# A change to a kernel

A Trainium2 kernel in raw Bass. Each change is traced through the code before it is run; then its result is given, and at the end why.

## The inputs

The reference program's inputs, by name, type and shape:

~~~text
x: float32 [128, 128, 384]
adj: bool [128, 128, 128]
L0_gnn_Wq: float32 [384, 384]
L0_gnn_bq: float32 [384]
L0_gnn_Wk: float32 [384, 384]
L0_gnn_bk: float32 [384]
L0_gnn_Wv: float32 [384, 384]
L0_gnn_bv: float32 [384]
L0_gnn_Wf: float32 [384, 384]
L0_gnn_bf: float32 [384]
L1_gnn_Wq: float32 [384, 384]
L1_gnn_bq: float32 [384]
L1_gnn_Wk: float32 [384, 384]
L1_gnn_bk: float32 [384]
L1_gnn_Wv: float32 [384, 384]
L1_gnn_bv: float32 [384]
L1_gnn_Wf: float32 [384, 384]
L1_gnn_bf: float32 [384]
~~~

## The kernel

This version passes the check below. Parts that the changes do not touch are left out, as marked.

~~~python
from contextlib import ExitStack
import numpy as np
import concourse.bass as bass
from concourse import mybir
F32 = mybir.dt.float32
F16 = mybir.dt.float16
U8 = mybir.dt.uint8
I32 = mybir.dt.int32
ALU = mybir.AluOpType
ACT = mybir.ActivationFunctionType
AX_X = mybir.AxisListType.X
P = 128
EPS = 1e-5
NEG = 9000000000000000.0
LAYERS = 2
def build(nc, x, adj, layers, out):
    GRAPHS, NODES, H = x.shape
    HEADS = 6
    DH = H // HEADS
    KT = H // P
    PER = 4
    TOK = PER * NODES
    GROUPS = GRAPHS // PER
    PAIRS = HEADS // 2
    assert NODES == P and GROUPS % 2 == 0
    HS = 4.0
    PROJ_TOP = 2.0 ** 12
    OUT_TOP = 2.0 ** 8
    LEAST = 2.0 ** -20
    FIRST, LAST = -1, LAYERS * GROUPS
    AHEAD = 4
    X_BUFFERS = 7
    CONSTS = 4
    CHUNKS = 2 * KT
    SQ = 32
    QUADS = P // SQ
    RUN = KT * SQ
    P_RUN = HEADS * SQ
    PIECES = (((0, 1), (2, 3)), ((4, 5), (6, 7, 8)), ((9, 10), (11, 12)), ((13, 14), (15, 16, 17)))
    QK_BANKS = 2
    def exists(t):
        return 0 <= t <= LAST - 1
    def unit_no(t):
        return min(t, LAST)
    def layer_of(t):
        return 0 if t < AHEAD else 1 if t >= LAST - AHEAD else (t - AHEAD + 1) % 2
# ... lines 47 to 52 left out
    def first_layer_slot(group):
        return group if group < AHEAD else 2 * group - AHEAD + 1
    def chunks_done(i, part):
        return [p // KT for p in PIECES[i][part] if p % KT == KT - 1]
    def unit_count(t, each=1, plus=0):
        return each * unit_no(t) + plus
    def group_count(t, each=1, plus=0):
        return each * group_of(t) + plus
    def adj_count(t):
        return 16 * (unit_no(t) // 2 + 1)
    def x_count(group):
        return 16 * (group // X_BUFFERS + 1)
    def wait(eng, sem, value):
        if value > 0:
            eng.wait_ge(sem, value)
    def graph_at(t, i, steps):
        return t + (i + steps) // PER, (i + steps) % PER
    def pair_at(t, i):
        return [] if i % 2 else [graph_at(t, i, -4), graph_at(t, i, -3)]
    A, B = LAST - 2, LAST - 1
    SPARE = [(GROUPS - AHEAD - 1 - k) % X_BUFFERS for k in range(2)]
    def over_slots(slot):
        for t in range(1, A):
            slot(t)
    with ExitStack() as ctx:
        def sb(name, shape, dt):
            return ctx.enter_context(nc.sbuf_tensor(name, shape, dt))
        def bank(name):
            return ctx.enter_context(nc.psum_tensor(name, [P, 512], F32))
        def sem(name):
            return ctx.enter_context(nc.semaphore(name))
        NAMES = ("q", "k", "v", "f")
        w_raw = [[sb(f"w{n}_raw{l}", [P, KT, H], F32) for n in NAMES] for l in range(LAYERS)]
        w_hi = [[sb(f"w{n}_hi{l}", [P, KT, H], F16) for n in NAMES] for l in range(LAYERS)]
        w_lo = [[sb(f"w{n}_lo{l}", [P, KT, H], F16) for n in NAMES] for l in range(LAYERS)]
        bias_rows = [sb(f"bias_rows{l}", [3 * KT, P], F32) for l in range(LAYERS)]
        bias_raw = [sb(f"bias_raw{l}", [P, 3 * KT], F32) for l in range(LAYERS)]
        qk_bias_raw = [bias_raw[l][:, 0:2 * KT].rearrange("p (j c) -> p j c", j=2) for l in range(LAYERS)]
        v_bias_raw = [bias_raw[l][:, 2 * KT:3 * KT] for l in range(LAYERS)]
# ... lines 92 to 123 left out
        h_moved = [sb(f"h_moved{k}", [P, QUADS, RUN], F32) for k in range(2)]
        p_blocks = [sb(f"p_blocks{k}", [P, QUADS, P_RUN], F32) for k in range(2)]
        p_moved = [sb(f"p_moved{k}", [P, QUADS, P_RUN], F32) for k in range(2)]
        v_bias_wide = x_tile[X_BUFFERS - 1][:, 0, :].rearrange("p (c k) -> p c k", c=KT)
        f_bias_raw = x_tile[X_BUFFERS - 1][0:1, 1, :]
        h_dram = nc.dram_tensor("h_dram", (PER, QUADS, SQ, QUADS, RUN), F32, kind="Internal").ap()
        p_dram = nc.dram_tensor("p_dram", (PER, QUADS, SQ, QUADS, P_RUN), F32, kind="Internal").ap()
        ht_hi = [sb(f"ht_hi{b}", [P, KT, TOK], F16) for b in range(2)]
        ht_lo = [sb(f"ht_lo{b}", [P, KT, TOK], F16) for b in range(2)]
        qk_hi = [sb(f"qk_hi{b}", [P, 2 * KT, TOK], F16) for b in range(2)]
        qk_lo = [sb(f"qk_lo{b}", [P, 2 * KT, TOK], F16) for b in range(2)]
        v = [sb(f"v{b}", [P, PER, H], F32) for b in range(2)]
        probs = [sb(f"probs{k}", [P, HEADS, NODES], F32) for k in range(2)]
        row_min = [sb(f"row_min{k}", [P, HEADS], F32) for k in range(2)]
        row_sum = [sb(f"row_sum{k}", [P, HEADS], F32) for k in range(2)]
        row_rcp = [sb(f"row_rcp{k}", [P, HEADS], F32) for k in range(2)]
        ct_hi = [sb(f"ct_hi{k}", [P, KT, NODES], F16) for k in range(2)]
        ct_lo = [sb(f"ct_lo{k}", [P, KT, NODES], F16) for k in range(2)]
        ps_scores = [bank(f"ps_scores{k}") for k in range(4)]
        ps_shared = [bank("ps_shared0"), bank("ps_shared1")]
        ps_qk = [bank(f"ps_qk{k}") for k in range(QK_BANKS)]
        CAST_ORDER = (2, 0, 1, 3)
# ... lines 146 to 165 left out
        weights_set = sem("weights_set")
# ... lines 167 to 179 left out
        h_blocked = sem("h_blocked")
        h_kept = [sem(f"h_kept{i}") for i in range(PER)]
        h_back = [sem(f"h_back{i}") for i in range(PER)]
        ht_hi_set = sem("ht_hi_set")
        ht_set = sem("ht_set")
        v_projected = sem("v_projected")
        v_set = sem("v_set")
        qk_projected = sem("qk_projected")
        qk_hi_set = sem("qk_hi_set")
        qk_set = sem("qk_set")
        scored = sem("scored")
        masked = sem("masked")
        exp_done = sem("exp_done")
        rcp_ready = sem("rcp_ready")
        probs_ready = sem("probs_ready")
        p_blocked = sem("p_blocked")
        p_kept = [sem(f"p_kept{i}") for i in range(PER)]
        p_back = [sem(f"p_back{i}") for i in range(PER)]
        ctx_summed = sem("ctx_summed")
        ct_hi_set = sem("ct_hi_set")
        ct_set = sem("ct_set")
        out_summed = sem("out_summed")
        out_added = sem("out_added")
        stored = [sem(f"stored{i}") for i in range(PER)]
        def x_of(t):
            return x_tile[group_of(t) % X_BUFFERS]
        def probs_of(t, i):
# ... lines 207 to 209 left out
            return probs[i % 2][:, :, :]
        def score_bank(i, odd):
            return ps_scores[2 * (i % 2) + odd]
        def ctx_bank(i):
            return ps_shared[i % 2]
        def out_bank(i):
            return ps_shared[i % 2]
        def v_bank(t, i):
            return ps_qk[i % 2] if t == B else ps_shared[1] if t == 1 else ps_shared[1 - i % 2]
        def small_bank(l):
            return (ps_scores[3], ps_shared[0])[l]
        def first_bank(i):
            return (ps_qk[0], ps_qk[1], ps_scores[0], ps_scores[1])[i]
        def sum_bank(l):
            return (ps_scores[2], ps_shared[0])[l]
        ps_value = small_bank(0)
        def moved_in_order(tile):
            return tile[:, :, :].rearrange("p a (c k) -> p c a k", c=KT)
        def in_order(view):
            return view.rearrange("p c (a k) -> p c a k", a=QUADS)
# ... lines 230 to 233 left out
        def _(sp):
# ... lines 235 to 243 left out
            def load_adj(t):
# ... lines 245 to 247 left out
                sp.dma_start(adj_u8[unit_no(t) % 2][:, :, :],
                             adj[first:first + PER, :, :].rearrange("b q k -> q b k")
                             ).then_inc(adj_loaded[unit_no(t) % 2], 16)
            def load_biases(l):
                for j, b in enumerate(("bq", "bk", "bv")):
# ... lines 253 to 257 left out
            def load_out_bias(l):
                wait(sp, out_bias_summed, l)
                sp.dma_start(f_bias_raw[:, :], layers[l]["bf"].rearrange("(a n) -> a n", a=1)).then_inc(f_loaded, 16)
            def keep_blocks(t, i, blocked, blocks, dram, kept, back):
                wait(sp, back[i], unit_count(t, 16 * QUADS))
                wait(sp, blocked, unit_count(t, PER, i + 1))
                sp.dma_start(dram[i, :, :, :, :].rearrange("a r b n -> (a r) b n"), blocks[i % 2][:, :, :]
                             ).then_inc(kept[i], 16)
            def bring_back(t, i, dram, moved, kept, back, taken):
                wait(sp, taken, unit_count(t, PER, i - 1))
                wait(sp, kept[i], unit_count(t, 16, 16))
                for quad in range(QUADS):
                    sp.dma_start(moved[i % 2][quad * SQ:(quad + 1) * SQ, :, :],
                                 dram[i, :, :, quad, :].rearrange("a r n -> r a n")).then_inc(back[i], 16)
            def keep_probs(t, i):
                keep_blocks(t, i, p_blocked, p_blocks, p_dram, p_kept, p_back)
            def bring_probs(t, i):
                bring_back(t, i, p_dram, p_moved, p_kept, p_back, ctx_summed)
            def keep_h(t, i):
                keep_blocks(t - 1, i, h_blocked, h_blocks, h_dram, h_kept, h_back)
            def bring_h(t, i):
                bring_back(t - 1, i, h_dram, h_moved, h_kept, h_back, ht_set)
            def store(t, i):
                graph = group_count(t, PER, i)
                sp.wait_ge(out_added, unit_count(t, PER, i + 1))
                sp.dma_start(out[graph:graph + 1, :, :].rearrange("b n d -> n (b d)"),
                             x_of(t)[:, i, :]).then_inc(stored[i], 16)
            def slot(t):
                for i in range(PER):
                    pu, pi = graph_at(t, i, -2)
                    hu, hi = graph_at(t, i, 9)
                    su, si = graph_at(t, i, -5)
                    if exists(pu):
                        keep_probs(pu, pi)
                    if exists(hu):
                        keep_h(hu, hi)
                    if exists(su) and layer_of(su) == 1:
                        store(su, si)
                    if i == 0 and exists(t + 2):
                        load_adj(t + 2)
                    if exists(t + 4) and layer_of(t + 4) == 0:
                        load_x(t + 4, i)
                    if exists(pu):
                        bring_probs(pu, pi)
                    if exists(hu):
                        bring_h(hu, hi)
            def last_units():
                keep_probs(A - 1, 2)
                store(A - 2, 3)
                keep_probs(A - 1, 3)
                bring_probs(A - 1, 2)
                bring_probs(A - 1, 3)
                keep_probs(A, 0)
                keep_probs(A, 1)
                bring_probs(A, 0)
                bring_probs(A, 1)
                store(A - 1, 0)
                store(A - 1, 1)
                store(A - 1, 2)
                keep_probs(A, 2)
                keep_probs(A, 3)
                store(A - 1, 3)
                bring_probs(A, 2)
                bring_probs(A, 3)
                keep_probs(B, 0)
                store(A, 0)
                store(A, 1)
                keep_probs(B, 1)
                bring_probs(B, 0)
                bring_probs(B, 1)
                keep_probs(B, 2)
                keep_probs(B, 3)
                bring_probs(B, 2)
                bring_probs(B, 3)
                store(A, 2)
                store(A, 3)
                store(B, 0)
                store(B, 1)
                store(B, 2)
                store(B, 3)
# ... lines 338 to 395 left out
        def _(pool):
# ... lines 397 to 407 left out
            def add_out_bias(t, i):
                l = layer_of(t)
                xs = x_of(t)[:, i, :]
                pool.wait_ge(h_ready, unit_count(t, PER, i + 1))
                if unit_no(t) <= AHEAD and i == 0:
                    pool.wait_ge(out_bias_set, l + 1)
                nc.gpsimd.tensor_tensor(xs, xs, out_bias[l][:, :], ALU.add).then_inc(res_ready, 1)
            def scale_probs(t, i):
                pool.wait_ge(rcp_ready, unit_count(t, PER, i + 1))
                nc.gpsimd.tensor_tensor(probs_of(t, i), probs_of(t, i),
                                        row_rcp[i % 2][:, :].rearrange("p (a o) -> p a o", o=1)
                                        .to_broadcast([P, HEADS, NODES]), ALU.mult).then_inc(probs_ready, 1)
            def h_lo(t, i):
                b, rows = unit_no(t) % 2, slice(i * NODES, (i + 1) * NODES)
                pool.wait_ge(ht_hi_set, unit_count(t, PER, i + 1))
                nc.gpsimd.tensor_tensor(in_order(ht_lo[b][:, :, rows]), moved_in_order(h_moved[i % 2]),
                                        in_order(ht_hi[b][:, :, rows]), ALU.subtract).then_inc(ht_set, 1)
            def slot(t):
                for i in range(PER):
                    nu, ni = graph_at(t, i, 10)
                    hu, hi = graph_at(t, i, 8)
                    pu, pi = graph_at(t, i, -1)
                    if exists(nu):
                        norm(nu, ni)
                    if exists(t + 1):
                        add_out_bias(t + 1, i)
                    if exists(pu):
                        scale_probs(pu, pi)
                    if exists(hu):
                        h_lo(hu, hi)
            def last_units():
                add_out_bias(B, 0)
                add_out_bias(B, 1)
                add_out_bias(B, 2)
                scale_probs(A - 1, 3)
                scale_probs(A, 0)
                scale_probs(A, 1)
                add_out_bias(B, 3)
                scale_probs(A, 2)
                scale_probs(A, 3)
                scale_probs(B, 0)
                scale_probs(B, 1)
                scale_probs(B, 2)
                scale_probs(B, 3)
            nc.gpsimd.memset(minus_half[:, :], -0.5).then_inc(consts_set, 1)
            nc.gpsimd.memset(ones[:, :], 1.0).then_inc(consts_set, 1)
            nc.gpsimd.memset(ident[:, :], 0.0).then_inc(consts_set, 1)
# ... lines 455 to 489 left out
        def _(pe):
# ... lines 491 to 526 left out
            def turn_first(i):
                pe.wait_ge(h_ready, i + 1)
                for c in range(KT):
                    mm = pe.transpose(first_bank(i)[:, c * P:(c + 1) * P], h[i % 2][:, c * P:(c + 1) * P], ident[:, :])
                mm.then_inc(first_turned, 1)
            def h_split(t, graphs):
                if t == 0:
                    pe.wait_ge(first_set, graphs)
                else:
                    pe.wait_ge(ht_set, unit_count(t - 1, PER, graphs))
            def project_v(t, i):
                b, l = unit_no(t) % 2, layer_of(t)
                h_split(t, i + 1)
                if unit_no(t) <= AHEAD and i == 0:
                    pe.wait_ge(weights_set, 4 * l + CAST_ORDER.index(2) + 1)
                cu, ci = graph_at(t, i, -7)
                ou, oi = graph_at(t, i, -9)
                if t == B:
                    pe.wait_ge(qk_set, unit_count(B, CHUNKS, CHUNKS - 1 + min(i, 1)))
                    if i >= 2:
                        pe.wait_ge(v_set, unit_count(t, PER, i - 1))
                elif t == 1:
                    pe.wait_ge(v_set, unit_count(t, PER, i if i else -1))
                elif i % 2 == 0 and exists(cu):
                    pe.wait_ge(ct_set, unit_count(cu, PER, ci + 1))
                elif i % 2 and exists(ou):
                    pe.wait_ge(out_added, unit_count(ou, PER, oi + 1))
                else:
                    wait(pe, v_set, unit_count(t, PER, i - 1))
                rows = slice(i * NODES, (i + 1) * NODES)
                for c in range(KT):
                    mm = three(v_bank(t, i)[:, 0:H], ht_hi[b][:, c, rows], ht_lo[b][:, c, rows], w_hi[l][2][:, c, :],
                               w_lo[l][2][:, c, :], c == 0, c == KT - 1)
                mm.then_inc(v_projected, 1)
            def project_qk(t, piece):
                b, l = unit_no(t) % 2, layer_of(t)
                chunk, c = piece // KT, piece % KT
                if piece == 0:
                    h_split(t, PER)
                if c == 0 and chunk % KT == 0 and unit_no(t) <= AHEAD:
                    pe.wait_ge(weights_set, 4 * l + CAST_ORDER.index(chunk // KT) + 1)
                if c == 0:
                    wait(pe, qk_set, unit_count(t, CHUNKS, chunk - QK_BANKS + 1))
                which, cols = chunk // KT, slice((chunk % KT) * P, (chunk % KT + 1) * P)
                mm = three(ps_qk[chunk % QK_BANKS][:, :], w_hi[l][which][:, c, cols],
                           w_lo[l][which][:, c, cols], ht_hi[b][:, c, :], ht_lo[b][:, c, :], c == 0, c == KT - 1)
                if c == KT - 1:
                    mm.then_inc(qk_projected, 1)
            def apply_probs(t, i):
                b = unit_no(t) % 2
                vu, vi = graph_at(t, i, 7)
                if t == 0 and i < 2:
                    pe.wait_ge(v_set, unit_count(1, PER, PER))
                    pe.wait_ge(largest_taken, LAYERS)
                    pe.wait_ge(out_bias_set, LAYERS)
                elif i % 2 == 0 and vu < B:
                    pe.wait_ge(v_set, unit_count(vu, PER, vi + 1))
                else:
                    pe.wait_ge(out_added, unit_count(t, PER, i - 1))
                    pe.wait_ge(v_set, unit_count(t, PER, i + 1))
                pe.wait_ge(p_back[i], unit_count(t, 16 * QUADS, 16 * QUADS))
                turned = p_moved[i % 2][:, :, :].rearrange("p a (s k) -> p s a k", s=HEADS)
                for c in range(PAIRS):
                    for odd in range(2):
                        hd = 2 * c + odd
                        mm = pe.matmul(ctx_bank(i)[odd * DH:(odd + 1) * DH, c * P:(c + 1) * P],
                                       v[b][:, i, hd * DH:(hd + 1) * DH], turned[:, odd * PAIRS + c, :, :],
                                       start=True, stop=True)
                mm.then_inc(ctx_summed, 1)
            def score(t, i):
                b = unit_no(t) % 2
                if i == 0:
                    pe.wait_ge(qk_set, unit_count(t, CHUNKS, CHUNKS))
                if (t, i) == (0, 0):
                    pe.wait_ge(scales_set, 1)
                    pe.wait_ge(out_bias_set, 1)
                wait(pe, masked, unit_count(t, PER, i - 1))
                cols = slice(i * NODES, (i + 1) * NODES)
                for c in range(PAIRS):
                    for q, k, first, last in ((qk_hi, qk_hi, True, False), (qk_hi, qk_lo, False, False),
                                              (qk_lo, qk_hi, False, True)):
                        for odd in range(2):
                            rows = slice(odd * DH, (odd + 1) * DH)
                            mm = pe.matmul(score_bank(i, odd)[:, c * P:(c + 1) * P], q[b][rows, c, cols],
                                           k[b][rows, KT + c, cols], start=first, stop=last)
                mm.then_inc(scored, 1)
            def output(t, i):
                l = layer_of(t)
                vu, vi = graph_at(t, i, 7)
                if i % 2 and vu < B:
                    pe.wait_ge(v_set, unit_count(vu, PER, vi + 1))
                pe.wait_ge(ct_set, unit_count(t, PER, i + 1))
                if unit_no(t) <= AHEAD and i == 0:
                    pe.wait_ge(weights_set, 4 * l + CAST_ORDER.index(3) + 1)
                for c in range(KT):
                    mm = three(out_bank(i)[:, 0:H], ct_hi[i % 2][:, c, :], ct_lo[i % 2][:, c, :], w_hi[l][3][:, c, :],
                               w_lo[l][3][:, c, :], c == 0, c == KT - 1)
                mm.then_inc(out_summed, 1)
            def slot(t):
                for i in range(PER):
                    ou, oi = graph_at(t, i, -4)
                    if exists(t) and i % 2 == 0:
                        score(t, i)
                        score(t, i + 1)
                    for pu, pi in pair_at(t, i):
                        if exists(pu):
                            apply_probs(pu, pi)
                    if exists(t + 1):
                        for piece in PIECES[i][0] + PIECES[i][1]:
                            project_qk(t + 1, piece)
                    if exists(t + 1):
                        project_v(t + 1, i)
                    if exists(ou):
                        output(ou, oi)
            def last_units():
                score(A, 0)
                project_qk(B, 0)
                score(A, 1)
                score(A, 2)
                for piece in range(1, 6):
                    project_qk(B, piece)
                apply_probs(A - 1, 0)
                apply_probs(A - 1, 1)
                score(A, 3)
                for piece in range(6, 14):
                    project_qk(B, piece)
                output(A - 1, 0)
                output(A - 1, 1)
                for piece in range(14, 16):
                    project_qk(B, piece)
                apply_probs(A - 1, 2)
                apply_probs(A - 1, 3)
                for piece in range(16, 18):
                    project_qk(B, piece)
                output(A - 1, 2)
                score(B, 0)
                score(B, 1)
                output(A - 1, 3)
                score(B, 2)
                score(B, 3)
                apply_probs(A, 0)
                apply_probs(A, 1)
                project_v(B, 0)
                output(A, 0)
                output(A, 1)
                apply_probs(A, 2)
                apply_probs(A, 3)
                project_v(B, 1)
                output(A, 2)
                output(A, 3)
                project_v(B, 2)
                apply_probs(B, 0)
                project_v(B, 3)
                apply_probs(B, 1)
                output(B, 0)
                output(B, 1)
                apply_probs(B, 2)
                apply_probs(B, 3)
                output(B, 2)
                output(B, 3)
# ... lines 687 to 731 left out
        def _(act):
# ... lines 733 to 745 left out
            def h_hi(t, i):
                b, rows = unit_no(t) % 2, slice(i * NODES, (i + 1) * NODES)
                if i == 0:
                    wait(act, qk_projected, unit_count(t - 2, CHUNKS, CHUNKS))
                if t == 0:
                    act.wait_ge(first_turned, i + 1)
                    nc.scalar.activation(ht_hi[0][:, :, rows], first_bank(i)[:, 0:H].rearrange("p (c k) -> p c k", c=KT),
                                         ACT.Copy).then_inc(ht_hi_set, 1)
                    return
                act.wait_ge(h_back[i], unit_count(t - 1, 16 * QUADS, 16 * QUADS))
                nc.scalar.activation(in_order(ht_hi[b][:, :, rows]), moved_in_order(h_moved[i % 2]), ACT.Copy
                                     ).then_inc(ht_hi_set, 1)
            def v_out(t, i):
                b = unit_no(t) % 2
                vu, vi = graph_at(t, i, -2 * PER)
                wait(act, ctx_summed, unit_count(vu, PER, vi + 1))
                act.wait_ge(v_projected, unit_count(t, PER, i + 1))
                nc.scalar.activation(v[b][:, i, :], v_bank(t, i)[:, 0:H], ACT.Copy).then_inc(v_set, 1)
            def qk_hi_out(t, chunk):
                b = unit_no(t) % 2
                if t in (0, AHEAD) and chunk == 0:
                    act.wait_ge(scales_set, layer_of(t) + 1)
                act.wait_ge(qk_projected, unit_count(t, CHUNKS, chunk + 1))
                nc.scalar.activation(qk_hi[b][:, chunk, :], ps_qk[chunk % QK_BANKS][:, :], ACT.Identity,
                                     bias=qk_bias[layer_of(t)][:, chunk // KT, chunk % KT:chunk % KT + 1]
                                     ).then_inc(qk_hi_set, 1)
            def ctx_hi(t, i):
                wait(act, out_summed, unit_count(t, PER, i - 1))
                act.wait_ge(ctx_summed, unit_count(t, PER, i + 1))
                nc.scalar.activation(ct_hi[i % 2][:, :, :], ctx_bank(i)[:, 0:H].rearrange("p (c k) -> p c k", c=KT),
                                     ACT.Copy).then_inc(ct_hi_set, 1)
            def exp(t, i):
                wait(act, rcp_ready, unit_count(t, PER, i - 1))
                act.wait_ge(masked, unit_count(t, PER, i + 1))
                tile = probs_of(t, i)
                for s in range(HEADS):
                    ins = nc.scalar.activation(tile[:, s, :], tile[:, s, :], ACT.Exp,
                                               bias=row_min[i % 2][:, s:s + 1], scale=-1.0,
                                               accum_out=row_sum[i % 2][:, s:s + 1])
                ins.then_inc(exp_done, 1)
            def make_mask(t):
                b, l = unit_no(t) % 2, layer_of(t)
                if t in (0, AHEAD):
                    act.wait_ge(scales_set, l + 1)
                act.wait_ge(adj_loaded[b], adj_count(t))
                nc.scalar.activation(mask[b][:, :, :], adj_u8[b][:, :, :], ACT.Identity,
                                     bias=mask_shift[l][:, :], scale=mask_scale[l][:, :]).then_inc(mask_set, 1)
            def slot(t):
                for i in range(PER):
                    nu, ni = graph_at(t, i, 10)
                    pu, pi = graph_at(t, i, -1)
                    hu, hi = graph_at(t, i, 8)
                    if exists(pu):
                        exp(pu, pi)
                    if t == 1:
                        weights_hi(1, CAST_ORDER[i])
                    for cu, ci in pair_at(t, i):
                        if exists(cu):
                            ctx_hi(cu, ci)
                    if exists(t + 1):
                        for chunk in chunks_done(i, 0):
                            qk_hi_out(t + 1, chunk)
                    if exists(nu):
                        relu(nu, ni)
                    if exists(hu):
                        h_hi(hu, hi)
                    if exists(t + 1):
                        if i == 2:
                            make_mask(t + 1)
                        for chunk in chunks_done(i, 1):
                            qk_hi_out(t + 1, chunk)
                        v_out(t + 1, i)
            def last_units():
                exp(A - 1, 3)
                make_mask(B)
                exp(A, 0)
                qk_hi_out(B, 0)
                qk_hi_out(B, 1)
                ctx_hi(A - 1, 0)
                exp(A, 1)
                qk_hi_out(B, 2)
                ctx_hi(A - 1, 1)
                exp(A, 2)
                qk_hi_out(B, 3)
                exp(A, 3)
                ctx_hi(A - 1, 2)
                qk_hi_out(B, 4)
                qk_hi_out(B, 5)
                ctx_hi(A - 1, 3)
                exp(B, 0)
                ctx_hi(A, 0)
                ctx_hi(A, 1)
                exp(B, 1)
                exp(B, 2)
                ctx_hi(A, 2)
                ctx_hi(A, 3)
                exp(B, 3)
                v_out(B, 0)
                v_out(B, 1)
                v_out(B, 2)
                ctx_hi(B, 0)
                ctx_hi(B, 1)
                v_out(B, 3)
                ctx_hi(B, 2)
                ctx_hi(B, 3)
# ... lines 851 to 907 left out
        def _(dve):
# ... lines 909 to 985 left out
            def statistics(t, i):
                done = unit_count(t, PER, i + 1)
                g = group_of(t)
                wait(dve, norm_ready, unit_count(t, PER, i - 1))
                if layer_of(t) == 0:
                    dve.wait_ge(x_loaded[g % X_BUFFERS][i], x_count(g))
                if layer_of(t) == 1:
                    dve.wait_ge(out_added, unit_count(first_layer_slot(g), PER, i + 1))
                xs = x_of(t)[:, i, :]
                nc.vector.bn_stats(stats[i % 2][:, :], xs).then_inc(stats_found, 1)
                wait(dve, stats_found, done)
                nc.vector.bn_aggr(mean_var[i % 2][:, :], stats[i % 2][:, :]).then_inc(mean_found, 1)
# ... lines 998 to 1000 left out
            def h_turn(t, i):
                du, di = graph_at(t, i, -2)
                if du >= 1:
                    dve.wait_ge(h_kept[di], unit_count(du - 1, 16, 16))
                wait(dve, h_ready, unit_count(t, PER, i + 1))
                turn_blocks(h_blocks[i % 2][:, :, :], h[i % 2][:, :], KT).then_inc(h_blocked, 1)
            def probs_turn(t, i):
                du, di = graph_at(t, i, -2)
                if exists(du):
                    wait(dve, p_kept[di], unit_count(du, 16, 16))
                wait(dve, probs_ready, unit_count(t, PER, i + 1))
                turn_blocks(p_blocks[i % 2][:, :, :], probs_of(t, i).rearrange("p a k -> p (a k)"), HEADS
                            ).then_inc(p_blocked, 1)
            def invert_sums(t, i):
                wait(dve, exp_done, unit_count(t, PER, i + 1))
                wait(dve, probs_ready, unit_count(t, PER, i - 1))
                nc.vector.reciprocal(row_rcp[i % 2][:, :], row_sum[i % 2][:, :]).then_inc(rcp_ready, 1)
            def ctx_lo(t, i):
                dve.wait_ge(ct_hi_set, unit_count(t, PER, i + 1))
                nc.vector.tensor_tensor(ct_lo[i % 2][:, :, :], ctx_bank(i)[:, 0:H].rearrange("p (c k) -> p c k", c=KT),
                                        ct_hi[i % 2][:, :, :], ALU.subtract).then_inc(ct_set, 1)
            def qk_lo_out(t, chunk):
                b = unit_no(t) % 2
                dve.wait_ge(qk_hi_set, unit_count(t, CHUNKS, chunk + 1))
                nc.vector.scalar_tensor_tensor(
                    out=qk_lo[b][:, chunk, :], in0=ps_qk[chunk % QK_BANKS][:, :],
                    scalar=qk_bias[layer_of(t)][:, chunk // KT, chunk % KT:chunk % KT + 1],
                    in1=qk_hi[b][:, chunk, :], op0=ALU.add, op1=ALU.subtract).then_inc(qk_set, 1)
            def mask_and_min(t, i):
                b = unit_no(t) % 2
                if i == 0:
                    wait(dve, mask_set, unit_count(t, 1, 1))
                if t < B:
                    wait(dve, p_blocked, unit_count(t, PER, i - 1))
                else:
                    for k in range(2 * (i % 2), 2 * (i % 2) + 2):
                        dve.wait_ge(stored[k], 16 * (GROUPS - AHEAD - i // 2))
                    dve.wait_ge(exp_done, unit_count(t, PER, i - 1))
                wait(dve, scored, unit_count(t, PER, i + 1))
                tile = probs_of(t, i)
                for s in range(HEADS):
                    ins = nc.vector.tensor_tensor_reduce(
                        tile[:, s, :], score_bank(i, s // PAIRS)[:, (s % PAIRS) * P:(s % PAIRS + 1) * P],
                        mask[b][:, i, :], minus_scale[layer_of(t)][:, :], 3.0e38, ALU.add, ALU.min,
                        row_min[i % 2][:, s:s + 1])
                ins.then_inc(masked, 1)
            def add_residual(t, i):
                l = layer_of(t)
                dve.wait_ge(res_ready, unit_count(t, PER, i + 1))
                dve.wait_ge(out_summed, unit_count(t, PER, i + 1))
                xs = x_of(t)[:, i, :]
                nc.vector.scalar_tensor_tensor(out=xs, in0=out_bank(i)[:, 0:H], scalar=out_scale[l][:, :], in1=xs,
                                               op0=ALU.mult, op1=ALU.add).then_inc(out_added, 1)
            def slot(t):
                for i in range(PER):
                    hu, hi = graph_at(t, i, 9)
                    ou, oi = graph_at(t, i, -5)
                    pu, pi = graph_at(t, i, -2)
                    eu, ei = graph_at(t, i, -1)
                    su, si = graph_at(t, i, 11)
                    if exists(pu):
                        probs_turn(pu, pi)
                    if exists(ou):
                        add_residual(ou, oi)
                    if exists(hu):
                        h_turn(hu, hi)
                    if exists(su):
                        statistics(su, si)
                    if exists(eu):
                        invert_sums(eu, ei)
                    if exists(t):
                        mask_and_min(t, i)
                    for cu, ci in pair_at(t, i):
                        if exists(cu):
                            ctx_lo(cu, ci)
                    if t == 1:
                        weights_lo(1, CAST_ORDER[i])
                    if exists(t + 1):
                        for chunk in chunks_done(i, 0) + chunks_done(i, 1):
                            qk_lo_out(t + 1, chunk)
            def last_units():
                probs_turn(A - 1, 2)
                add_residual(A - 2, 3)
                mask_and_min(A, 0)
                invert_sums(A - 1, 3)
                probs_turn(A - 1, 3)
                mask_and_min(A, 1)
                invert_sums(A, 0)
                qk_lo_out(B, 0)
                qk_lo_out(B, 1)
                ctx_lo(A - 1, 0)
                probs_turn(A, 0)
                mask_and_min(A, 2)
                invert_sums(A, 1)
                qk_lo_out(B, 2)
                ctx_lo(A - 1, 1)
                probs_turn(A, 1)
                mask_and_min(A, 3)
                invert_sums(A, 2)
                add_residual(A - 1, 0)
                qk_lo_out(B, 3)
                add_residual(A - 1, 1)
                invert_sums(A, 3)
                probs_turn(A, 2)
                ctx_lo(A - 1, 2)
                probs_turn(A, 3)
                qk_lo_out(B, 4)
                qk_lo_out(B, 5)
                ctx_lo(A - 1, 3)
                add_residual(A - 1, 2)
                mask_and_min(B, 0)
                mask_and_min(B, 1)
                add_residual(A - 1, 3)
                mask_and_min(B, 2)
                invert_sums(B, 0)
                ctx_lo(A, 0)
                mask_and_min(B, 3)
                ctx_lo(A, 1)
                probs_turn(B, 0)
                invert_sums(B, 1)
                add_residual(A, 0)
                add_residual(A, 1)
                probs_turn(B, 1)
                invert_sums(B, 2)
                ctx_lo(A, 2)
                ctx_lo(A, 3)
                add_residual(A, 2)
                invert_sums(B, 3)
                probs_turn(B, 2)
                probs_turn(B, 3)
                add_residual(A, 3)
                ctx_lo(B, 0)
                ctx_lo(B, 1)
                add_residual(B, 0)
                add_residual(B, 1)
                ctx_lo(B, 2)
                ctx_lo(B, 3)
                add_residual(B, 2)
                add_residual(B, 3)
# ... lines 1140 to 1221 left out
_WEIGHTS = ("Wq", "bq", "Wk", "bk", "Wv", "bv", "Wf", "bf")
def kernel(**inputs):
# ... lines 1224 to 1227 left out
    for name, a in inputs.items():
        a = np.ascontiguousarray(a)
        arrays[f"in_{name}"] = a
        aps[name] = nc.dram_tensor(f"in_{name}", a.shape, mybir.dt.from_np(a.dtype), kind="ExternalInput").ap()
    out = nc.dram_tensor("out_x", inputs["x"].shape, F32, kind="ExternalOutput").ap()
# ... lines 1233 to 1237 left out
~~~

## The check

Each version is built for the chip and then run in the instruction-level simulator with its race detector on. The run must end, and the outputs must be finite and agree with the reference within bounds. A version can fail by a data race, a semaphore race, a deadlock, NaN or inf, wrong values, a read of memory that it has not written, or a refusal by the build. The simulator fills memory that was never written with NaN and refuses most reads of bytes that still belong to an earlier tile.

## Change 1, to the kernel above

~~~diff
--- before.py
+++ after.py
@@ -30,6 +30,7 @@
     FIRST, LAST = -1, LAYERS * GROUPS
     AHEAD = 4
     X_BUFFERS = 7
+    V_SLOTS = 10
     CONSTS = 4
     CHUNKS = 2 * KT
     SQ = 32
@@ -68,8 +69,13 @@
     def graph_at(t, i, steps):
         return t + (i + steps) // PER, (i + steps) % PER
     def pair_at(t, i):
-        return [] if i % 2 else [graph_at(t, i, -4), graph_at(t, i, -3)]
+        return [] if i % 2 else [graph_at(t, i, -5), graph_at(t, i, -4)]
     A, B = LAST - 2, LAST - 1
+    HALVED = 2
+    def halved(t):
+        return HALVED <= t < A - 1
+    def halved_count(t, i):
+        return PER * (t - HALVED) + i + 1
     SPARE = [(GROUPS - AHEAD - 1 - k) % X_BUFFERS for k in range(2)]
     def over_slots(slot):
         for t in range(1, A):
@@ -82,7 +88,9 @@
         def sem(name):
             return ctx.enter_context(nc.semaphore(name))
         NAMES = ("q", "k", "v", "f")
-        w_raw = [[sb(f"w{n}_raw{l}", [P, KT, H], F32) for n in NAMES] for l in range(LAYERS)]
+        p_half = [sb(f"p_half{k}", [P, KT, 2 * H], F16) for k in range(2)]
+        w_raw = [[sb(f"w{n}_raw{l}", [P, KT, H], F32)[:, :, :] if l or j >= 2 else p_half[j][:, :, :].bitcast(F32)
+                  for j, n in enumerate(NAMES)] for l in range(LAYERS)]
         w_hi = [[sb(f"w{n}_hi{l}", [P, KT, H], F16) for n in NAMES] for l in range(LAYERS)]
         w_lo = [[sb(f"w{n}_lo{l}", [P, KT, H], F16) for n in NAMES] for l in range(LAYERS)]
         bias_rows = [sb(f"bias_rows{l}", [3 * KT, P], F32) for l in range(LAYERS)]
@@ -132,7 +140,7 @@
         ht_lo = [sb(f"ht_lo{b}", [P, KT, TOK], F16) for b in range(2)]
         qk_hi = [sb(f"qk_hi{b}", [P, 2 * KT, TOK], F16) for b in range(2)]
         qk_lo = [sb(f"qk_lo{b}", [P, 2 * KT, TOK], F16) for b in range(2)]
-        v = [sb(f"v{b}", [P, PER, H], F32) for b in range(2)]
+        v = sb("v", [P, V_SLOTS, H], F32)
         probs = [sb(f"probs{k}", [P, HEADS, NODES], F32) for k in range(2)]
         row_min = [sb(f"row_min{k}", [P, HEADS], F32) for k in range(2)]
         row_sum = [sb(f"row_sum{k}", [P, HEADS], F32) for k in range(2)]
@@ -183,6 +191,7 @@
         ht_hi_set = sem("ht_hi_set")
         ht_set = sem("ht_set")
         v_projected = sem("v_projected")
+        v_hi_set = sem("v_hi_set")
         v_set = sem("v_set")
         qk_projected = sem("qk_projected")
         qk_hi_set = sem("qk_hi_set")
@@ -195,6 +204,8 @@
         p_blocked = sem("p_blocked")
         p_kept = [sem(f"p_kept{i}") for i in range(PER)]
         p_back = [sem(f"p_back{i}") for i in range(PER)]
+        p_hi_set = sem("p_hi_set")
+        p_set = sem("p_set")
         ctx_summed = sem("ctx_summed")
         ct_hi_set = sem("ct_hi_set")
         ct_set = sem("ct_set")
@@ -215,7 +226,13 @@
         def out_bank(i):
             return ps_shared[i % 2]
         def v_bank(t, i):
-            return ps_qk[i % 2] if t == B else ps_shared[1] if t == 1 else ps_shared[1 - i % 2]
+            return ps_qk[i % 2] if t == B else ps_shared[1 - i % 2] if t == 0 else ps_shared[1] if t == 1 else ps_shared[i % 2]
+        def v_of(t, i):
+            return v[:, (PER * t + i) % V_SLOTS, :]
+        def v_part(t, i, part):
+            return v_of(t, i).bitcast(F16)[:, part * H:(part + 1) * H]
+        def p_part(i, part):
+            return p_half[i % 2][:, part, :]
         def small_bank(l):
             return (ps_scores[3], ps_shared[0])[l]
         def first_bank(i):
@@ -263,8 +280,7 @@
                 wait(sp, blocked, unit_count(t, PER, i + 1))
                 sp.dma_start(dram[i, :, :, :, :].rearrange("a r b n -> (a r) b n"), blocks[i % 2][:, :, :]
                              ).then_inc(kept[i], 16)
-            def bring_back(t, i, dram, moved, kept, back, taken):
-                wait(sp, taken, unit_count(t, PER, i - 1))
+            def bring_back(t, i, dram, moved, kept, back):
                 wait(sp, kept[i], unit_count(t, 16, 16))
                 for quad in range(QUADS):
                     sp.dma_start(moved[i % 2][quad * SQ:(quad + 1) * SQ, :, :],
@@ -272,11 +288,17 @@
             def keep_probs(t, i):
                 keep_blocks(t, i, p_blocked, p_blocks, p_dram, p_kept, p_back)
             def bring_probs(t, i):
-                bring_back(t, i, p_dram, p_moved, p_kept, p_back, ctx_summed)
+                du, di = graph_at(t, i, -2)
+                if halved(du):
+                    sp.wait_ge(p_set, halved_count(du, di))
+                else:
+                    wait(sp, ctx_summed, unit_count(t, PER, i - 1))
+                bring_back(t, i, p_dram, p_moved, p_kept, p_back)
             def keep_h(t, i):
                 keep_blocks(t - 1, i, h_blocked, h_blocks, h_dram, h_kept, h_back)
             def bring_h(t, i):
-                bring_back(t - 1, i, h_dram, h_moved, h_kept, h_back, ht_set)
+                wait(sp, ht_set, unit_count(t - 1, PER, i - 1))
+                bring_back(t - 1, i, h_dram, h_moved, h_kept, h_back)
             def store(t, i):
                 graph = group_count(t, PER, i)
                 sp.wait_ge(out_added, unit_count(t, PER, i + 1))
@@ -286,7 +308,7 @@
                 for i in range(PER):
                     pu, pi = graph_at(t, i, -2)
                     hu, hi = graph_at(t, i, 9)
-                    su, si = graph_at(t, i, -5)
+                    su, si = graph_at(t, i, -6)
                     if exists(pu):
                         keep_probs(pu, pi)
                     if exists(hu):
@@ -297,12 +319,16 @@
                         load_adj(t + 2)
                     if exists(t + 4) and layer_of(t + 4) == 0:
                         load_x(t + 4, i)
-                    if exists(pu):
+                    late = i % 2 and pu < HALVED
+                    if exists(pu) and not late:
                         bring_probs(pu, pi)
                     if exists(hu):
                         bring_h(hu, hi)
+                    if exists(pu) and late:
+                        bring_probs(pu, pi)
             def last_units():
                 keep_probs(A - 1, 2)
+                store(A - 2, 2)
                 store(A - 2, 3)
                 keep_probs(A - 1, 3)
                 bring_probs(A - 1, 2)
@@ -422,17 +448,24 @@
                 pool.wait_ge(ht_hi_set, unit_count(t, PER, i + 1))
                 nc.gpsimd.tensor_tensor(in_order(ht_lo[b][:, :, rows]), moved_in_order(h_moved[i % 2]),
                                         in_order(ht_hi[b][:, :, rows]), ALU.subtract).then_inc(ht_set, 1)
+            def p_lo(t, i):
+                pool.wait_ge(p_hi_set, halved_count(t, i))
+                nc.gpsimd.tensor_tensor(p_part(i, 1), p_moved[i % 2][:, :, :].rearrange("p a n -> p (a n)"), p_part(i, 0),
+                                        ALU.subtract).then_inc(p_set, 1)
             def slot(t):
                 for i in range(PER):
                     nu, ni = graph_at(t, i, 10)
                     hu, hi = graph_at(t, i, 8)
                     pu, pi = graph_at(t, i, -1)
+                    lu, li = graph_at(t, i, -3)
                     if exists(nu):
                         norm(nu, ni)
                     if exists(t + 1):
                         add_out_bias(t + 1, i)
                     if exists(pu):
                         scale_probs(pu, pi)
+                    if halved(lu):
+                        p_lo(lu, li)
                     if exists(hu):
                         h_lo(hu, hi)
             def last_units():
@@ -539,8 +572,8 @@
                 h_split(t, i + 1)
                 if unit_no(t) <= AHEAD and i == 0:
                     pe.wait_ge(weights_set, 4 * l + CAST_ORDER.index(2) + 1)
-                cu, ci = graph_at(t, i, -7)
-                ou, oi = graph_at(t, i, -9)
+                cu, ci = graph_at(t, i, -8)
+                ou, oi = graph_at(t, i, -10)
                 if t == B:
                     pe.wait_ge(qk_set, unit_count(B, CHUNKS, CHUNKS - 1 + min(i, 1)))
                     if i >= 2:
@@ -551,6 +584,8 @@
                     pe.wait_ge(ct_set, unit_count(cu, PER, ci + 1))
                 elif i % 2 and exists(ou):
                     pe.wait_ge(out_added, unit_count(ou, PER, oi + 1))
+                elif t == 2:
+                    pe.wait_ge(v_set, unit_count(t, PER))
                 else:
                     wait(pe, v_set, unit_count(t, PER, i - 1))
                 rows = slice(i * NODES, (i + 1) * NODES)
@@ -573,25 +608,29 @@
                 if c == KT - 1:
                     mm.then_inc(qk_projected, 1)
             def apply_probs(t, i):
-                b = unit_no(t) % 2
-                vu, vi = graph_at(t, i, 7)
-                if t == 0 and i < 2:
-                    pe.wait_ge(v_set, unit_count(1, PER, PER))
+                vu, vi = graph_at(t, i, 8)
+                if i % 2 and vu < B:
+                    pe.wait_ge(v_set, unit_count(vu, PER, vi + 1))
+                else:
+                    wait(pe, out_added, unit_count(t, PER, i - 1))
+                    pe.wait_ge(v_set, unit_count(t, PER, i + 1))
+                if (t, i) == (0, 0):
                     pe.wait_ge(largest_taken, LAYERS)
                     pe.wait_ge(out_bias_set, LAYERS)
-                elif i % 2 == 0 and vu < B:
-                    pe.wait_ge(v_set, unit_count(vu, PER, vi + 1))
+                if halved(t):
+                    pe.wait_ge(p_set, halved_count(t, i))
+                    terms = [(v_part(t, i, a), p_part(i, b)) for a, b in ((0, 0), (1, 0), (0, 1))]
                 else:
-                    pe.wait_ge(out_added, unit_count(t, PER, i - 1))
-                    pe.wait_ge(v_set, unit_count(t, PER, i + 1))
-                pe.wait_ge(p_back[i], unit_count(t, 16 * QUADS, 16 * QUADS))
-                turned = p_moved[i % 2][:, :, :].rearrange("p a (s k) -> p s a k", s=HEADS)
+                    pe.wait_ge(p_back[i], unit_count(t, 16 * QUADS, 16 * QUADS))
+                    terms = [(v_of(t, i), p_moved[i % 2][:, :, :].rearrange("p a n -> p (a n)"))]
                 for c in range(PAIRS):
-                    for odd in range(2):
-                        hd = 2 * c + odd
-                        mm = pe.matmul(ctx_bank(i)[odd * DH:(odd + 1) * DH, c * P:(c + 1) * P],
-                                       v[b][:, i, hd * DH:(hd + 1) * DH], turned[:, odd * PAIRS + c, :, :],
-                                       start=True, stop=True)
+                    for k, (values, turned) in enumerate(terms):
+                        turned = turned.rearrange("p (a s k) -> p s a k", a=QUADS, s=HEADS)
+                        for odd in range(2):
+                            hd = 2 * c + odd
+                            mm = pe.matmul(ctx_bank(i)[odd * DH:(odd + 1) * DH, c * P:(c + 1) * P],
+                                           values[:, hd * DH:(hd + 1) * DH], turned[:, odd * PAIRS + c, :, :],
+                                           start=k == 0, stop=k == len(terms) - 1)
                 mm.then_inc(ctx_summed, 1)
             def score(t, i):
                 b = unit_no(t) % 2
@@ -612,8 +651,8 @@
                 mm.then_inc(scored, 1)
             def output(t, i):
                 l = layer_of(t)
-                vu, vi = graph_at(t, i, 7)
-                if i % 2 and vu < B:
+                vu, vi = graph_at(t, i, 8)
+                if i % 2 == 0 and vu < B:
                     pe.wait_ge(v_set, unit_count(vu, PER, vi + 1))
                 pe.wait_ge(ct_set, unit_count(t, PER, i + 1))
                 if unit_no(t) <= AHEAD and i == 0:
@@ -624,7 +663,7 @@
                 mm.then_inc(out_summed, 1)
             def slot(t):
                 for i in range(PER):
-                    ou, oi = graph_at(t, i, -4)
+                    ou, oi = graph_at(t, i, -5)
                     if exists(t) and i % 2 == 0:
                         score(t, i)
                         score(t, i + 1)
@@ -640,10 +679,14 @@
                         output(ou, oi)
             def last_units():
                 score(A, 0)
+                apply_probs(A - 2, 3)
                 project_qk(B, 0)
                 score(A, 1)
+                project_qk(B, 1)
+                project_qk(B, 2)
+                output(A - 2, 3)
                 score(A, 2)
-                for piece in range(1, 6):
+                for piece in range(3, 6):
                     project_qk(B, piece)
                 apply_probs(A - 1, 0)
                 apply_probs(A - 1, 1)
@@ -756,11 +799,21 @@
                 nc.scalar.activation(in_order(ht_hi[b][:, :, rows]), moved_in_order(h_moved[i % 2]), ACT.Copy
                                      ).then_inc(ht_hi_set, 1)
             def v_out(t, i):
-                b = unit_no(t) % 2
-                vu, vi = graph_at(t, i, -2 * PER)
-                wait(act, ctx_summed, unit_count(vu, PER, vi + 1))
+                wait(act, ctx_summed, unit_count(t, PER, i + 1 - V_SLOTS))
                 act.wait_ge(v_projected, unit_count(t, PER, i + 1))
-                nc.scalar.activation(v[b][:, i, :], v_bank(t, i)[:, 0:H], ACT.Copy).then_inc(v_set, 1)
+                if halved(t):
+                    nc.scalar.activation(v_part(t, i, 0), v_bank(t, i)[:, 0:H], ACT.Copy).then_inc(v_hi_set, 1)
+                    return
+                if t == A - 1 and i == 0:
+                    act.wait_ge(v_set, unit_count(t, PER))
+                nc.scalar.activation(v_of(t, i), v_bank(t, i)[:, 0:H], ACT.Copy).then_inc(v_set, 1)
+            def p_hi(t, i):
+                if (t, i) == (HALVED, 0):
+                    act.wait_ge(weights_set, CAST_ORDER.index(1) + 1)
+                act.wait_ge(p_back[i], unit_count(t, 16 * QUADS, 16 * QUADS))
+                act.wait_ge(ctx_summed, unit_count(t, PER, i - 1))
+                nc.scalar.activation(p_part(i, 0), p_moved[i % 2][:, :, :].rearrange("p a n -> p (a n)"), ACT.Copy
+                                     ).then_inc(p_hi_set, 1)
             def qk_hi_out(t, chunk):
                 b = unit_no(t) % 2
                 if t in (0, AHEAD) and chunk == 0:
@@ -802,6 +855,9 @@
                     for cu, ci in pair_at(t, i):
                         if exists(cu):
                             ctx_hi(cu, ci)
+                    lu, li = graph_at(t, i, -3)
+                    if halved(lu):
+                        p_hi(lu, li)
                     if exists(t + 1):
                         for chunk in chunks_done(i, 0):
                             qk_hi_out(t + 1, chunk)
@@ -817,6 +873,7 @@
                         v_out(t + 1, i)
             def last_units():
                 exp(A - 1, 3)
+                ctx_hi(A - 2, 3)
                 make_mask(B)
                 exp(A, 0)
                 qk_hi_out(B, 0)
@@ -1015,6 +1072,10 @@
                 wait(dve, exp_done, unit_count(t, PER, i + 1))
                 wait(dve, probs_ready, unit_count(t, PER, i - 1))
                 nc.vector.reciprocal(row_rcp[i % 2][:, :], row_sum[i % 2][:, :]).then_inc(rcp_ready, 1)
+            def v_lo(t, i):
+                dve.wait_ge(v_hi_set, halved_count(t, i))
+                nc.vector.tensor_tensor(v_part(t, i, 1), v_bank(t, i)[:, 0:H], v_part(t, i, 0), ALU.subtract
+                                        ).then_inc(v_set, 1)
             def ctx_lo(t, i):
                 dve.wait_ge(ct_hi_set, unit_count(t, PER, i + 1))
                 nc.vector.tensor_tensor(ct_lo[i % 2][:, :, :], ctx_bank(i)[:, 0:H].rearrange("p (c k) -> p c k", c=KT),
@@ -1054,18 +1115,24 @@
             def slot(t):
                 for i in range(PER):
                     hu, hi = graph_at(t, i, 9)
-                    ou, oi = graph_at(t, i, -5)
+                    ou, oi = graph_at(t, i, -6)
                     pu, pi = graph_at(t, i, -2)
                     eu, ei = graph_at(t, i, -1)
-                    su, si = graph_at(t, i, 11)
+                    sums = [graph_at(t, i, k) for k in (11, 10)]
+                    vu, vi = graph_at(t, i, 3)
+                    if i % 2 == 0 and exists(ou):
+                        add_residual(ou, oi)
                     if exists(pu):
                         probs_turn(pu, pi)
-                    if exists(ou):
+                    if i % 2 and exists(ou):
                         add_residual(ou, oi)
+                    if i % 2 and halved(vu):
+                        v_lo(vu, vi)
                     if exists(hu):
                         h_turn(hu, hi)
-                    if exists(su):
-                        statistics(su, si)
+                    for k, (su, si) in enumerate(sums):
+                        if exists(su) and (su in (AHEAD, B)) == (k == 1):
+                            statistics(su, si)
                     if exists(eu):
                         invert_sums(eu, ei)
                     if exists(t):
@@ -1078,12 +1145,16 @@
                     if exists(t + 1):
                         for chunk in chunks_done(i, 0) + chunks_done(i, 1):
                             qk_lo_out(t + 1, chunk)
+                    if i % 2 and halved(t + 1):
+                        v_lo(t + 1, i)
             def last_units():
+                add_residual(A - 2, 2)
                 probs_turn(A - 1, 2)
-                add_residual(A - 2, 3)
                 mask_and_min(A, 0)
+                ctx_lo(A - 2, 3)
                 invert_sums(A - 1, 3)
                 probs_turn(A - 1, 3)
+                add_residual(A - 2, 3)
                 mask_and_min(A, 1)
                 invert_sums(A, 0)
                 qk_lo_out(B, 0)
~~~

### Trace

1. The hunks in diff order.
   - `V_SLOTS = 10`; `pair_at` moves from -4/-3 to -5/-4; `halved(t)` covers units 2 to A-2.
   - `p_half` takes the place of the raw q and k weights of layer 0; `v` becomes a ring of 10 slots.
   - New semaphores are `v_hi_set`, `p_hi_set` and `p_set`. `v_bank` uses `ps_shared[i % 2]` from unit 2, with halves `v_part` and `p_part`.
   - SP: the buffer wait moves from `bring_back` into its callers, `store` moves to -6, and some `bring_probs` go after `bring_h`.
   - Pool gains `p_lo`.
   - PE: waits in `project_v`, `apply_probs` and `output` shift, `apply_probs` uses three fp16 terms, and `output` moves to -5.
   - ACT: `v_out` splits, `p_hi` is new.
   - DVE: `v_lo` is new, `add_residual` moves to -6, and `statistics` runs at +11 or +10. The tail lists are edited to match.

2. Shapes. `PIECES` has 18 entries, so 2·KT·KT = 18, KT = 3, H = 384, DH = 64. `p_moved` rows hold QUADS·P_RUN = 4·192 = 768 values and `p_part` holds 2H = 768. `v_of` bitcast to fp16 gives 768, two halves of 384. These agree. `p_lo` runs on Pool with SBUF operands only; `v_lo` has one PSUM input, `v_bank`, so both are legal.

3. Bank 0 for a middle slot t. PE order is apply(t-1,0), project_v(t+1,0), output(t-1,0), apply(t-1,2), project_v(t+1,2), output(t-1,2). project_v(t+1,0) waits on `ct_set` of `graph_at(t+1,0,-8)` = (t-1,0). output(t-1,0) waits on `v_set` of (t+1,0). apply(t-1,2) waits `out_added` ≥ 4(t-1)+1, which is (t-1,0). Each predecessor is covered.

4. Bank 1 runs apply(t-2,3), output(t-2,3), project_v(t+1,1), apply(t-1,1), output(t-1,1), project_v(t+1,3). project_v(t+1,1) waits `out_added` of `graph_at(t+1,1,-10)` = (t-2,3). apply(t-1,1) waits `v_set` of (t+1,1). First trip: project_v(2,1) finds `ou` = (-1,3) absent and takes the `t == 2` branch, `v_set` ≥ 8, so v_out(1,3) has left bank 1.

5. Does apply(0,0) lose a needed wait, since `v_set` ≥ 8 became ≥ 1? The last projection in its bank 0 was project_v(0,3). PE earlier issued project_v(1,1) after `v_set` ≥ 5, which includes (0,3). For the projection that order suffices; the bank's use as `small_bank(1)` and `sum_bank(1)` is left to the waits for `largest_taken` and `out_bias_set`, which stay.

6. Accumulation in `apply_probs`: each `c` opens with `k == 0` and finishes before the next `c`; the two `odd` halves lie on partitions 0-63 and 64-127, separate quadrants. The Trainium skill's PSUM page states that `first_mm` clears bits, not data, over the bank and the written quadrants, so finished columns survive.

7. The ring: v_out of index n = 4t+i waits `ctx_summed` ≥ n-9, the apply of index n-10, the slot's last reader. For v_out(t+1,3) that is (t-1,1), issued by PE at i = 2 of slot t, before project_v(t+1,3). No cycle.

8. `p_moved` and `p_half`. bring(t,i) waits `p_set` of two graphs back when halved, else `ctx_summed`. `p_hi(t,i)` waits `ctx_summed` ≥ 4t+i-1, the last reader of that half. For unit 2 it also waits `weights_set` ≥ 3, the q and k casts of layer 0. Other readers of those raw weights stand in left-out lines. bring(1,1) in slot 1 waits for apply(0,3) in PE slot 2; that apply needs p_back(0,3) and `v_set` ≥ 12, neither of which needs a later SP instruction.

9. `add_residual` at -6 against `statistics`. Layer 1 waits `out_added` at `first_layer_slot(g)`. Unit AHEAD = 4 is group 0, so statistics(4,3) needs add_residual(0,3), now issued at 4t+i-6 = 3, slot 2, i = 1. At +11, statistics(4,3) would stand in slot 2, i = 0, ahead of it on DVE. The +10 exception moves it to slot 2, i = 1, after `if i % 2 and exists(ou): add_residual(ou, oi)`. That dependency is met.

10. Does the exception keep the order of `statistics`? The loop is `for k, (su, si) in enumerate(sums)` with `sums` for `(11, 10)`. By hand:
    - slot 1, i = 1: +11 gives (4,0), in (AHEAD, B), skipped; +10 gives (3,3), skipped, having run one trip earlier at +11.
    - slot 1, i = 2: +11 gives (4,1), skipped; +10 gives (4,0), run.
    - slot 1, i = 3: +10 runs (4,1). Slot 2, i = 0: +10 runs (4,2).
    - slot 2, i = 1: +11 gives 1+11 = 12, so (5,0). Unit 5 is not in (4, B), and `False == (k == 1)` holds at k = 0: statistics(5,0) runs. Then k = 1 gives (4,3), and statistics(4,3) runs.
   So (5,0) is issued before (4,3) on DVE.

11. Does any count depend on that order? `done = unit_count(t, PER, i + 1)` is 4·5+1 = 21 for (5,0). `bn_stats(...).then_inc(stats_found, 1)` gives one increment per graph. Before this point graphs (0,0) to (4,2), indices 0 to 18, contributed 19. The `bn_stats` of (5,0) makes 20. Next on the same queue comes `wait(dve, stats_found, done)`, that is ≥ 21. Every further increment, the `bn_stats` of (4,3) first, is behind that wait on DVE.

12. Could another increment supply the missing one? The printed code increments `stats_found` only here. In the version before, (5,0) followed (4,3), reaching 21 exactly; a spare increment would let each such wait pass before its own `bn_stats`, against the purpose of the count. Its earlier wait, `norm_ready` ≥ 19, concerns norm(4,2), whose statistics are complete, so DVE does reach the stuck point if not blocked sooner.

13. Is slot 2 really executed with unit 5 present and unequal to B? `over_slots` runs 1 to A-1. GROUPS is even and the layering needs at least AHEAD = 4 groups, so LAST ≥ 8, A ≥ 6, B ≥ 7. Slot 2 runs, unit 5 exists and is not B. At the other exception the order is harmless: after (B,3) nothing exists.

14. The tail. add_residual(A-2,3) follows ctx_lo(A-2,3); output(A-2,3) precedes score(A,2), which needs only mask_and_min(A,0), issued earlier by DVE. `v_set` changes hands at A-1 behind the `v_set` wait of v_out(A-1,0). These close, but lie after the stuck point.

15. Weighing. Banks, ring slots and fp16 halves are covered by waits. The order in step 10 makes DVE wait in slot 2, i = 1, for `stats_found` = 21 with 20 reachable, its missing increment behind itself. This holds on every schedule, so PE, ACT, Pool and SP then stall behind DVE. The forecast is a deadlock.

Verdict before the run: it deadlocks (chance of passing: 4 in 100).

### Result

The version deadlocked.

~~~text
DeadlockException: Deadlock detected!
simulate(): machine quiescent with 50 timeline(s) still parked — deadlock:
  core 0 I-28749: parked on SemWait { wait: SyncWait { sync_type: semaphore, id: 165, ant_name: Some("norm_ready"), wait_mode: sem_ge_imm, wait_value: Some(20), wait_reg: None }, receive_overhead_ns: 8 }
  core 0 I-287: parked on SemWait { wait: SyncWait { sync_type: semaphore, id: 203, ant_name: Some("ctx_summed"), wait_mode: sem_ge_imm, wait_value: Some(6), wait_reg: None }, receive_overhead_ns: 0 }
  core 0 I-35474: parked on SemWait { wait: SyncWait { sync_type: semaphore, id: 161, ant_name: Some("stats_found"), wait_mode: sem_ge_imm, wait_value: Some(21), wait_reg: None }, receive_overhead_ns: 7 }
  core 0 I-5462: parked on SemWait { wait: SyncWait { sync_type: semaphore, id: 162, ant_name: Some("mean_found"), wait_mode: sem_ge_imm, wait_value: Some(20), wait_reg: None }, receive_overhead_ns: 35 }
[cut]
~~~

## Trying a fix

Steps 10 and 11 found it: `stats_found` parked at 21 is the wait of statistics(5,0). In the cut message, `mean_found` 20 and `norm_ready` 20 fit the missing statistics(4,3). The repair must visit +10 before +11, so that graph order returns without losing the exception.

~~~diff
--- before.py
+++ after.py
@@ -1119,5 +1119,5 @@
                     pu, pi = graph_at(t, i, -2)
                     eu, ei = graph_at(t, i, -1)
-                    sums = [graph_at(t, i, k) for k in (11, 10)]
+                    sums = [graph_at(t, i, k) for k in (10, 11)]
                     vu, vi = graph_at(t, i, 3)
                     if i % 2 == 0 and exists(ou):
@@ -1132,5 +1132,5 @@
                         h_turn(hu, hi)
                     for k, (su, si) in enumerate(sums):
-                        if exists(su) and (su in (AHEAD, B)) == (k == 1):
+                        if exists(su) and (su in (AHEAD, B)) == (k == 0):
                             statistics(su, si)
                     if exists(eu):
~~~

In slot 2, i = 1, statistics(4,3) now raises `stats_found` to 20 and (5,0) to 21 before its wait. The wait of (5,0) for `norm_ready` 19 needs only norm(4,2), which Pool reaches without (4,3). No count or space changes. The hidden risk is a later race or a slip in the long tail, perhaps against left-out lines that read `p_half` or the x tiles; the printed waits there appear to close, so a pass is likelier than not. Chance of passing: 80 in 100.

The patched version passed the check.

The run confirms that DVE gets past slot 2, `i = 1`, and that the version passes in the simulator; it was not run on a chip. The patch cures the fault: the visiting order changes, no wait is loosened, and `add_residual` stays at -6 with the +10 exception, so nothing of the change is given up. That Pool reaches norm(4,2) without (4,3) rested on left-out lines.

## Why change 1 failed

The rule comes from the code: where a call raises a cumulative count and then waits on the same engine for that count by graph index, the calls must be issued in graph order on that engine. Before the change, one `statistics` per trip at +11 kept that order. A chip would hang too (not run): the Trainium skill's PSUM page makes VectorE's queue strict FIFO, and its hang page names unsatisfiable waits.

The trace in hindsight. The forecast was right. Steps 10 and 11 decided it and hold: the issue order, then the count. Step 12 argued partly from the purpose of the count that no left-out line increments `stats_found`; the parked wait shows that no spare increment arrived.

To carry over. When a change gives some graphs another offset in a loop, and the call raises a cumulative count and then waits for it by graph index on the same engine, run the trips where the offset switches and check that the lower graph is issued first on that engine.
